# A change to a kernel

A Trainium2 kernel in raw Bass for eight cores. Each change is traced through the code before it is run; then its result is given, and at the end why.

## The inputs

The reference program's inputs, by name, type and shape, before any split over the cores:

~~~text
L0_attn_x: float32 [4, 4096, 1024]
L0_attn_Wqkv_w: float32 [3072, 1024]
L0_attn_Wqkv_b: float32 [3072]
L0_attn_out_w: float32 [1024, 1024]
L0_attn_out_b: float32 [1024]
L0_ffn_wqkv: float32 [2, 1024, 1536]
L0_ffn_q_scale: float32 [2, 64]
L0_ffn_k_scale: float32 [2, 64]
L0_ffn_wo: float32 [2, 512, 1024]
L0_ffn_ln_g: float32 [2, 1024]
L0_ffn_ln_b: float32 [2, 1024]
L0_ffn_w1: float32 [2, 1024, 5460]
L0_ffn_b1: float32 [2, 5460]
L0_ffn_w2: float32 [2, 2730, 1024]
L0_ffn_b2: float32 [2, 1024]
L1_attn_Wq: float32 [1024, 1024]
L1_attn_Wk: float32 [1024, 1024]
L1_attn_Wv: float32 [1024, 1024]
L1_ffn_weight: float32 [1024, 1024]
L1_ffn_gate_w: float32 [8, 1024]
L1_ffn_lora_U: float32 [8, 16, 1024]
L1_ffn_lora_V: float32 [8, 1024, 16]
~~~

## The kernel

This version passes the check below. Parts that the changes do not touch are left out, as marked.

~~~python
import contextlib
import numpy as np
import concourse.bass as bass
import concourse.mybir as mybir
from concourse.bass_utils import run_bass_kernel_spmd
F32 = mybir.dt.float32
BF16 = mybir.dt.bfloat16
AF = mybir.ActivationFunctionType
# ... lines 9 to 18 stand in the diff
XWN = 5
# ... lines 20 to 25 left out
    def up(self, event, by=1):
        self.count += by
        self.values[(self.name, event)] = self.count
        return self.sem, by
    def up16(self, event):
        return self.up(event, 16)
    def at(self, event):
        return self.sem, self.values.get((self.name, event), 1)
    def now(self):
        return self.sem, self.count
# ... lines 36 to 39 left out
    def wait_ge(self, sem, value):
        if self.met.get(sem.name, 0) < value:
            self.met[sem.name] = value
            self.engine.wait_ge(sem, value)
def chunks4(lo, hi, w=4):
    return [list(range(j, min(hi, j + w))) for j in range(lo, hi, w)]
# ... lines 46 to 59 left out
class Program:
    def __init__(self, nc, ctx, values):
        self.nc = nc
        E = ctx.enter_context
        def din(name, shape, dt=F32):
            return nc.dram_tensor(name, shape, dt, kind="ExternalInput").ap()
        def dint(name, shape, dt=F32):
            return nc.dram_tensor(name, shape, dt, kind="Internal").ap()
# ... lines 68 to 71 left out
        self.xin = din("xin", [NTOK, D])
# ... lines 73 to 77 left out
        self.mask_sp_d = din("mask_sp", [4, TIL, 640])
        self.tab4_d = din("tab4", [NT, TIL, 256])
# ... lines 80 to 98 left out
        self.w_qkvT_d = din("w_l0a_qkvT", [D, 3 * D])
# ... lines 100 to 106 stand in the diff
        self.z_d = dint("z_d", [NTOK, D])
        self.x2_d = dint("x2_d", [NTOK, D])
        self.w1_st = dint("w1_st", [2, D, 5460], BF16)
        self.w2_st = dint("w2_st", [2, 2730, D], BF16)
        self.XW = sb("XW", [TIL, XWN, D], F32)
        SMB = sb("SMB", [TIL, NTOK + 4 * D], BF16)
        self.frow_b = SMB[0:1, 0:NTOK]
        self.biasq_b = SMB[0:1, NTOK:NTOK + 3 * D]
        self.biaso_b = SMB[0:1, NTOK + 3 * D:NTOK + 4 * D]
# ... lines 116 to 134 left out
        a_tile = self.a_tile = sb("a_tile", [TIL, 4, D], BF16)
# ... lines 136 to 144 left out
        self.mask_base = sb("mask_base_s", [TIL, 640], BF16)
        self.maskcur = sb("maskcur", [TIL, 640], BF16)
# ... lines 147 to 165 left out
        self.tb_raw = PTA[:, 4096:6144].bitcast(F32).rearrange("p (a b) -> p a b", b=256)
# ... lines 167 to 189 left out
        self.S = {n: Sig(E(nc.semaphore(n)), n, values) for n in SIGNALS}
# ... lines 191 to 198 left out
def key_runs(j):
    runs = []
    off = 0
    for t in range(j - 4, j + 1):
# ... lines 203 to 205 left out
        else:
# ... lines 207 to 223 stand in the diff
        for a in range(8):
            for part in range(6):
                s = slice(part * 910, (part + 1) * 910)
                buf = p.w1g_buf[:, len(out) % 2, :, :].rearrange("p a b -> p (a b)")[:, 0:910]
                r = slice(a * TIL, (a + 1) * TIL)
                out.append((p.w_ffn_w1_d[l, r, s], buf, p.w1_st[l, r, s]))
        for a in range(22):
            w = 42 if a == 21 else TIL
            buf = p.w1g_buf[:, len(out) % 2, :, :].rearrange("p a b -> p (a b)")[0:w, 0:1024]
# ... lines 233 to 235 left out
def pool_program(p, e):
    S, w = p.S, Waiter(e)
# ... lines 238 to 247 left out
        e.dma_start(out=p.woT_res[:, a, :], in_=p.w_outT_d[r, :]).then_inc(*S["wres_in"].up16(("A", "o", a)))
# ... lines 249 to 263 stand in the diff
                n += 1
    stage_end(p, w, e, 1)
    for l in range(2):
# ... lines 267 to 271 left out
        for c in range(4):
            for nh in range(2):
                e.dma_start(out=p.wo_rhs(c, nh),
                            in_=p.w_ffn_wo_d[l, c * TIL:(c + 1) * TIL, nh * 512:(nh + 1) * 512]
# ... lines 276 to 285 stand in the diff
        e.dma_start(out=p.bet_cur[:], in_=p.bet_d[l]).then_inc(*S["scale_in"].up16(("bet", l)))
# ... lines 287 to 293 left out
    e.dma_start(out=p.mask_base[:, 0:256], in_=p.m1_base_d).then_inc(*S["cast_in"].up16("m1"))
    e.dma_start(out=p.maskcur[:, 0:256], in_=p.m1_sp_d).then_inc(*S["mask_in"].up16("m1"))
    for b in range(len(E_BLOCKS)):
        for ni in range(16):
            ring = ni % 2
            wd = p.w_l1q_d if ni < 8 else p.w_l1k_d
            if b or ni >= 2:
                w.wait_ge(*S["projected"].at(("E", b, ni - 2) if ni >= 2 else ("E", b - 1, 14 + ni)))
# ... lines 302 to 315 left out
def sync_program(p, e):
    S, w = p.S, Waiter(e)
    e.dma_start(out=p.fpart[:], in_=p.fpart_d).then_inc(*S["const_in"].up16("fpart"))
# ... lines 319 to 325 stand in the diff
                    ).then_inc(*S["x_in%d" % (j % XWN)].up16((tag, j)))
    def store_x(j, dst, tag, ready):
        w.wait_ge(*ready)
        e.dma_start(out=dst[j * TIL:(j + 1) * TIL, :], in_=p.XW[:, j % XWN, :]
                    ).then_inc(*S["x_out%d" % (j % XWN)].up16((tag, j)))
    loaded = set()
    pieces = staging(p)
    n = 0
# ... lines 334 to 349 stand in the diff
    w.wait_ge(*S["stage_out1"].now())
# ... lines 351 to 381 stand in the diff
        w.wait_ge(*S["y_out"].now())
# ... lines 383 to 386 left out
        out_d = p.xl2_d if l == 0 else p.z_d
        q_lo = Q_LO[l]
        blocks = ffn_blocks(l)
        for bi, tiles in enumerate(blocks):
            for ii, j in enumerate(tiles):
# ... lines 392 to 396 left out
                e.dma_start(out=p.XW[:, j % XWN, :], in_=p.y_d[j * TIL:(j + 1) * TIL, :]
                            ).then_inc(*S["x_in%d" % (j % XWN)].up16(("C", l, j)))
# ... lines 399 to 443 left out
        stage_end(p, w, e, 3 + 2 * l)
# ... lines 445 to 457 stand in the diff
    for k in range(XWN):
# ... lines 459 to 485 stand in the diff
    for k in range(XWN):
        w.wait_ge(*S["x_out%d" % k].now())
def pe_transposes(p, e, src, n):
    for c in range(n):
        out = p.PS_T[:, c * TIL:(c + 1) * TIL]
        last = e.transpose(out, src(c), p.identb[:])
    return last
def pe_program(p, e):
    S, w = p.S, Waiter(e)
# ... lines 495 to 498 left out
    for b, tiles in enumerate(A_BLOCKS):
        nb = len(tiles)
        cols = nb * TIL
        ring = b % 2
        lo = tiles[0] * TIL
        for ii, j in enumerate(tiles):
            w.wait_ge(*S["dve"].at(("A", b, ii, "norm")))
# ... lines 506 to 523 stand in the diff
                         start=(d == 0), stop=False)
            e.matmul(p.quad[k][:, 0:cols], p.biasq_b[:, ni * TIL:(ni + 1) * TIL], p.frow_b[:, lo:lo + cols],
                     start=False, stop=True).then_inc(*S["projected"].up(("A", b, ni)))
        if b == 0:
            w.wait_ge(*S["wres_in"].at(("A", "o", 7)))
        for ii, j in enumerate(tiles):
            for nh in range(2):
# ... lines 531 to 535 left out
                else:
                    w.wait_ge(*S["act_evicted"].at(("A", b, "v", g - 4)))
# ... lines 538 to 544 left out
        for ii, j in enumerate(tiles):
# ... lines 546 to 549 left out
        w.wait_ge(*S["dve"].at(("A", b, nb - 1, "ktok")))
        w.wait_ge(*S["dve"].at(("A", b, "v", 2 * nb - 2)))
        w.wait_ge(*S["act_evicted"].at(("A", b, "v", 2 * nb - 1)))
        def outputs(ii, j):
            w.wait_ge(*S["act_evicted"].at(("A", j, "o", 1)))
            if ii:
                w.wait_ge(*S["dve"].at(("A", j - 1, "oT")))
            pe_transposes(p, e, lambda c: p.o_tok[:, c * TIL:(c + 1) * TIL], 8
                          ).then_inc(*S["xposed"].up(("A", j, "o")))
            w.wait_ge(*S["dve"].at(("A", j, "oT")))
            if ii:
                w.wait_ge(*S["dve"].at(("A", j - 1, "ynorm")))
            for nh in range(2):
                for c in range(8):
                    e.matmul(p.PS_MM[:, nh, :], p.oT_t[:, c, :], p.woT_res[:, c, nh * 512:(nh + 1) * 512],
                             start=(c == 0), stop=False)
                e.matmul(p.PS_MM[:, nh, :], p.frow_b[:, j * TIL:(j + 1) * TIL],
                         p.biaso_b[:, nh * 512:(nh + 1) * 512], start=False, stop=True
# ... lines 568 to 574 stand in the diff
                    w.wait_ge(*S["dve"].at(("A", j - 1, "masked", g + 2)))
# ... lines 576 to 579 left out
                                  start=True, stop=True)
# ... lines 581 to 591 stand in the diff
                    e.matmul(out, p.sT_m[:, hh, :], p.v_blk[:, ii, h * 64:(h + 1) * 64], start=True, stop=False)
                    mm = e.matmul(out, p.qT_blk[o:o + 64, q, sl], p.state_sb[o:o + 64, q * 64:(q + 1) * 64],
                                  start=False, stop=True)
# ... lines 595 to 608 stand in the diff
        stage_end(p, w, e, 2 + 2 * l)
# ... lines 610 to 615 left out
def pe_ffn_attn(p, e, w, l):
    S = p.S
    q_lo = Q_LO[l]
    blocks = ffn_attn_blocks(l)
    kv_lo = blocks[0][0]
    def prep(j, free):
        w.wait_ge(*S["act_evicted"].at(("B", l, j, "h")))
        if free:
# ... lines 624 to 637 stand in the diff
            if ii == 0 and bi:
# ... lines 639 to 641 left out
            for part in range(3):
                if g >= 4:
                    bg = g - 4
                    sig = S["act_evicted"] if bg % 3 == 1 else S["dve"]
                    w.wait_ge(*sig.at(("B", l, tiles[bg // 3], bg % 3)))
# ... lines 647 to 650 left out
                mm.then_inc(*S["projected"].up(("B", l, j, part)))
                g += 1
        for ii, j in enumerate(tiles):
            w.wait_ge(*S["dve"].at(("B", l, bi, "qfb")))
            w.wait_ge(*S["dve"].at(prev))
# ... lines 656 to 661 left out
            prev = ("B", l, j, "kT")
# ... lines 663 to 665 left out
        for ii, j in enumerate(tiles):
# ... lines 667 to 684 left out
            for h in range(8):
# ... lines 686 to 691 left out
                prev = ("B", l, j, "PT", h)
# ... lines 693 to 703 left out
            prev = ("B", l, j, "oT")
# ... lines 705 to 711 left out
    S = p.S
    w.wait_ge(*S["scale_in"].at(("b2", l)))
    for bi, tiles in enumerate(ffn_blocks(l)):
        nb = len(tiles)
        cols = nb * TIL
        for ii, j in enumerate(tiles):
# ... lines 718 to 756 left out
def pe_l1_attn(p, e, w):
    S = p.S
    prev = None
    w.wait_ge(*S["wres_in"].at(("E", 7)))
    for b, tiles in enumerate(E_BLOCKS):
        nb = len(tiles)
        cols = nb * TIL
        ring = b % 2
        for ii, j in enumerate(tiles):
# ... lines 766 to 770 left out
            prev = ("E", j, "xhT")
        w.wait_ge(*S["dve"].at(prev))
        for ni in range(16):
# ... lines 774 to 776 left out
            elif ni >= 2:
                w.wait_ge(*S["act_evicted"].at(("E", b, "q", ni - 2)))
# ... lines 779 to 783 left out
            mm.then_inc(*S["projected"].up(("E", b, ni)))
        for ii, j in enumerate(tiles):
            for nh in range(2):
# ... lines 787 to 790 left out
                mm.then_inc(*S["projected"].up(("E", j, "v", nh)))
        w.wait_ge(*S["dve"].at(("E", tiles[-1], "v", 1)))
# ... lines 793 to 806 stand in the diff
# ... lines 807 to 813 left out
            for h in range(16):
# ... lines 815 to 817 left out
                w.wait_ge(*S["dve"].at(prev))
                pe_transposes(p, e, lambda c: p.Pm[:, c * TIL:(c + 1) * TIL], 2
# ... lines 820 to 826 stand in the diff
# ... lines 827 to 830 left out
                mm.then_inc(*S["attended"].up(("E", j, h)))
def pe_l1_ffn(p, e, w):
# ... lines 833 to 839 stand in the diff
        pe_transposes(p, e, lambda c: p.o_tok[:, c * TIL:(c + 1) * TIL], 8
                      ).then_inc(*S["xposed"].up(("F", j, "h")))
        w.wait_ge(*S["dve"].at(("F", j, "oT")))
# ... lines 843 to 845 left out
# ... lines 846 to 852 stand in the diff
# ... lines 853 to 856 left out
        prev = ("F", j, "loraT")
        w.wait_ge(*S["dve"].at(prev))
# ... lines 859 to 861 left out
def act_squares(p, e, w, src, col, ready, event):
    S = p.S
    w.wait_ge(*ready)
    w.wait_ge(*S["act_stat"].now())
    e.activation(p.junk[:, 0:src.shape[-1]], src, AF.Square, bias=0.0, scale=1.0,
                 accum_out=p.stat[:, col:col + 1]).then_inc(*S["act_stat"].up(event))
def act_sqrt(p, e, w, sl, event):
    S = p.S
    w.wait_ge(*S["dve"].at(event + ("var",)))
    e.activation(p.stat2[:, sl], p.stat[:, sl], AF.Sqrt, bias=0.0, scale=1.0
                 ).then_inc(*S["act_stat"].up(event + ("std",)))
def act_copy(p, e, out, src, scale=1.0):
    return e.activation(out, src, AF.Identity, bias=0.0, scale=scale)
def act_program(p, e):
    S, w = p.S, Waiter(e)
    w.wait_ge(*S["dve"].at("init"))
    for b, tiles in enumerate(A_BLOCKS):
# ... lines 879 to 889 stand in the diff
        for g in range(1, 2 * nb, 2):
            w.wait_ge(*S["projected"].at(("A", b, "v", g)))
            act_copy(p, e, p.v_blk[:, g // 2, 512:1024], p.quad[g % 4]
                     ).then_inc(*S["act_evicted"].up(("A", b, "v", g)))
        def evict_o(ii, j):
            for bank in range(2):
                w.wait_ge(*S["attended"].at(("A", j, 2 * bank + 1)))
                if ii:
                    w.wait_ge(*S["xposed"].at(("A", j - 1, "o")))
                act_copy(p, e, p.o_tok[:, bank * 512:(bank + 1) * 512], p.PS_O[:, bank, :]
                         ).then_inc(*S["act_evicted"].up(("A", j, "o", bank)))
        def norm_o(j):
            w.wait_ge(*S["act_stat"].now())
            for nh in range(2):
                w.wait_ge(*S["outproj"].at(("A", j, nh)))
# ... lines 905 to 915 stand in the diff
# ... lines 916 to 918 left out
    for b, tiles in enumerate(D_BLOCKS):
        for ii, j in enumerate(tiles):
            act_squares(p, e, w, p.A2W[:, j % 4, :], ii, S["a2_in%d" % (j % 4)].at(("D", j)), ("D", b, "sq", ii))
        act_sqrt(p, e, w, slice(0, len(tiles)), ("D", b))
# ... lines 923 to 927 left out
def act_ffn_attn(p, e, w, l):
    S = p.S
    q_lo = Q_LO[l]
    blocks = ffn_attn_blocks(l)
    kv_lo = blocks[0][0]
    def prep(j):
        if l == 0:
            act_squares(p, e, w, p.XW[:, j % XWN, :], 0, S["x_in%d" % (j % XWN)].at(("B", l, j)), ("B", l, j, "sq"))
            act_sqrt(p, e, w, slice(0, 1), ("B", l, j))
# ... lines 937 to 946 stand in the diff
            prep(j)
            w.wait_ge(*S["projected"].at(("B", l, j, 1)))
            if bi:
                w.wait_ge(*S["dve"].at(("B", l, bi - 1, "kfb")))
            act_copy(p, e, p.kraw[:, ii, :], p.quad[(ii * 3 + 1) % 4]).then_inc(*S["act_evicted"].up(("B", l, j, 1)))
        for side in range(2):
# ... lines 953 to 956 left out
            else:
                w.wait_ge(*S["act_evicted"].at(("B", l, tiles[-1], 1)))
                w.wait_ge(*S["dve"].at(("B", l, bi, "qfb")))
            w.wait_ge(*S["act_stat"].now())
            e.activation(p.junk2v[:, 0:nb, :], raw[:, 0:nb, :], AF.Square, bias=0.0, scale=1.0
                         ).then_inc(*S["act_stat"].up(("B", l, bi, "sq", side)))
# ... lines 963 to 965 left out
        for ii, j in enumerate(tiles):
# ... lines 967 to 982 left out
def act_ffn(p, e, w, l):
    S = p.S
    w.wait_ge(*S["const_in"].at(("b1g", l)))
    for bi, tiles in enumerate(ffn_blocks(l)):
        nb = len(tiles)
# ... lines 988 to 990 left out
        for ii, j in enumerate(tiles):
            act_squares(p, e, w, p.A2W[:, ii, :], ii, S["a2_in%d" % ii].at(("C", l, j)), ("C", l, bi, "sq", ii))
        act_sqrt(p, e, w, slice(0, nb), ("C", l, bi))
        for cc in range(22):
            wd = 42 if cc == 21 else TIL
            w.wait_ge(*S["projected"].at(("C", l, bi, cc)))
# ... lines 997 to 1002 left out
def act_l1_attn(p, e, w):
    S = p.S
    for b, tiles in enumerate(E_BLOCKS):
        nb = len(tiles)
        cols = nb * TIL
        for ii, j in enumerate(tiles):
            if b and ii == 0:
                w.wait_ge(*S["dve"].at(("E", j - 1, "x3")))
            act_squares(p, e, w, p.XW[:, j % XWN, :], ii, S["x_in%d" % (j % XWN)].at(("E", j)), ("E", b, "sq", ii))
# ... lines 1012 to 1018 stand in the diff
            w.wait_ge(*S["projected"].at(("E", b, ni)))
# ... lines 1020 to 1027 stand in the diff
                    w.wait_ge(*S["xposed"].at(("E", j, "P", h - 1)))
# ... lines 1029 to 1031 left out
            w.wait_ge(*S["attended"].at(("E", j, 15)))
            w.wait_ge(*S["dve"].at(("E", j, "inv", 15)))
            for h in range(16):
                act_copy(p, e, p.ynorm[:, h * 64:(h + 1) * 64], p.PS_O[:, h // 8, (h % 8) * 64:(h % 8 + 1) * 64],
                         p.stati[:, 40 + h:41 + h]).then_inc(*S["act_evicted"].up(("E", j, "o", h)))
# ... lines 1037 to 1039 left out
    S = p.S
    for b, tiles in enumerate(F_BLOCKS):
        if b:
            w.wait_ge(*S["dve"].at(("F", tiles[0] - 1, "x4")))
        for ii, j in enumerate(tiles):
            act_squares(p, e, w, p.XW[:, j % XWN, :], ii, S["x_in%d" % (j % XWN)].at(("F", j)), ("F", b, "sq", ii))
        act_sqrt(p, e, w, slice(0, len(tiles)), ("F", b))
        for ii, j in enumerate(tiles):
# ... lines 1048 to 1061 left out
    V = p.S["dve"]
# ... lines 1063 to 1075 left out
    V = p.S["dve"]
    e.reduce_sum(p.stat2[:, col:col + 1].unsqueeze(2), src.unsqueeze(1), axis=AX.X).then_inc(*V.up(None))
def dve_two_halves(p, e, w, squares, event):
    V = p.S["dve"]
# ... lines 1080 to 1090 left out
def dve_spread(p, e, dst, event, n=8):
    V = p.S["dve"]
# ... lines 1093 to 1096 left out
def dve_program(p, e):
    S, w = p.S, Waiter(e)
    V = S["dve"]
# ... lines 1100 to 1106 left out
    for b, tiles in enumerate(A_BLOCKS):
        nb = len(tiles)
        cols = nb * TIL
        ring = b % 2
        for ii, j in enumerate(tiles):
# ... lines 1112 to 1115 left out
        for ii, j in enumerate(tiles):
            e.tensor_scalar(p.a_tile[:, ii, :], p.XW[:, j % XWN, :], p.statm[:, ii:ii + 1], p.stati[:, ii:ii + 1],
                            op0=ALU.subtract, op1=ALU.mult).then_inc(*V.up(("A", b, ii, "norm")))
        for ii, j in enumerate(tiles):
            w.wait_ge(*S["xposed"].at(("A", b, ii, "x")))
            dve_spread(p, e, lambda h: p.xhT[:, ring, 4 * h:4 * h + 4, ii * TIL:(ii + 1) * TIL], ("A", b, ii, "xhT"))
        for ni in range(8, 16):
            w.wait_ge(*S["projected"].at(("A", b, ni)))
            e.tensor_copy(p.kT_blk[:, ni - 8, 0:cols], p.quad[ni % 4][:, 0:cols]).then_inc(*V.up(("A", b, "k", ni)))
        for g in range(0, 2 * nb, 2):
            w.wait_ge(*S["projected"].at(("A", b, "v", g)))
            e.tensor_copy(p.v_blk[:, g // 2, 0:512], p.quad[g % 4]).then_inc(*V.up(("A", b, "v", g)))
        for ii, j in enumerate(tiles):
# ... lines 1129 to 1131 left out
        def outputs(j):
            w.wait_ge(*S["xposed"].at(("A", j, "o")))
            dve_spread(p, e, lambda h: p.oT_t[:, 4 * h:4 * h + 4, :], ("A", j, "oT"))
        def finish(j):
            dve_two_halves(p, e, w, lambda nh: S["act_stat"].at(("A", j, "osq", nh)), ("A", j, "o"))
            V.up(("A", j, "ynorm"), 0)
            w.wait_ge(*V.now())
            e.tensor_tensor(p.XW[:, j % XWN, :], p.XW[:, j % XWN, :], p.ynorm[:], op=ALU.add
# ... lines 1140 to 1146 stand in the diff
                w.wait_ge(*V.now())
# ... lines 1148 to 1150 left out
                                ).then_inc(*V.up(("A", j, "masked", g)))
# ... lines 1152 to 1164 stand in the diff
        stage_end(p, w, e, 2 + 2 * l)
        dve_ffn(p, e, w, l)
        stage_end(p, w, e, 3 + 2 * l)
    for b, tiles in enumerate(D_BLOCKS):
        for ii, j in enumerate(tiles):
# ... lines 1170 to 1172 left out
        dve_var(p, e, w, slice(0, len(tiles)), S["act_stat"].at(("D", b, "sq", len(tiles) - 1)), ("D", b))
        for ii, j in enumerate(tiles):
# ... lines 1175 to 1178 left out
            w.wait_ge(*S["x_in%d" % (j % XWN)].at(("D", j)))
# ... lines 1180 to 1185 left out
def dve_ffn_attn(p, e, w, l):
    S, V = p.S, p.S["dve"]
    q_lo = Q_LO[l]
    blocks = ffn_attn_blocks(l)
    kv_lo = blocks[0][0]
    w.wait_ge(*S["const_in"].at(("qs4", l)))
    def prep(j):
        if l == 0:
            w.wait_ge(*S["x_in%d" % (j % XWN)].at(("B", l, j)))
# ... lines 1195 to 1201 stand in the diff
        w.wait_ge(*S["xposed"].at(("B", l, j, "h")))
        hr = p.hT_ring[:, j % 2, :].rearrange("p (a b) -> p a b", b=129)
        hp = p.hT_ring[:, (j + 1) % 2, :].rearrange("p (a b) -> p a b", b=129)
        if j - 2 >= kv_lo:
            w.wait_ge(*S["projected"].at(("B", l, j - 2, 2)))
        w.wait_ge(*V.now())
# ... lines 1208 to 1214 stand in the diff
        w.wait_ge(*V.now())
        for t4 in range(4):
            sc = p.qs4[:, (0 if t4 < 2 else 2) + t4 % 2, :].unsqueeze(1).broadcast_to([TIL, nb, 64])
            e.tensor_tensor(p.tb_f[:, 0:nb, t4 * 64:(t4 + 1) * 64], p.tb_raw[:, 0:nb, t4 * 64:(t4 + 1) * 64], sc,
                            op=ALU.mult).then_inc(*V.up(("B", l, bi, "tbf")))
        for ii, j in enumerate(tiles):
            prep(j)
            w.wait_ge(*S["projected"].at(("B", l, j, 0)))
            w.wait_ge(*V.now())
            e.tensor_copy(p.qraw[:, ii, :], p.quad[(ii * 3) % 4]).then_inc(*V.up(("B", l, j, 0)))
            w.wait_ge(*S["projected"].at(("B", l, j, 2)))
            e.tensor_copy(p.v_roll[:, j % 8, :], p.quad[(ii * 3 + 2) % 4]).then_inc(*V.up(("B", l, j, 2)))
        for side in range(2):
# ... lines 1228 to 1255 left out
            if bi and side == 0:
                w.wait_ge(*S["xposed"].at(("B", l, blocks[bi - 1][-1], "k")))
            e.tensor_tensor(fb[:, 0:nb, :], p.junk2v[:, 0:nb, :], p.junk3v[:, 0:nb, :], op=ALU.add
                            ).then_inc(*V.up(("B", l, bi, "qfb" if side == 0 else "kfb")))
        for ii, j in enumerate(tiles):
# ... lines 1261 to 1263 left out
            dve_spread(p, e, lambda h: p.kT_roll[:, :, (j % 8) * TIL:(j % 8 + 1) * TIL], ("B", l, j, "kT"), 4)
# ... lines 1265 to 1271 stand in the diff
            else:
                w.wait_ge(*S["cast_in"].at(("mask", l)))
            slots = [p.PS_S, p.PS_MM[:].rearrange("p a b -> p (a b)")]
            for h in range(8):
# ... lines 1276 to 1284 left out
                if h == 0 and j > q_lo:
                    w.wait_ge(*S["act_evicted"].at(("B", l, j - 1, "o", 7)))
# ... lines 1287 to 1302 left out
def dve_ffn(p, e, w, l):
    S, V = p.S, p.S["dve"]
    w.wait_ge(*S["const_in"].at(("b1g", l)))
    w.wait_ge(*S["scale_in"].at(("b2", l)))
    for bi, tiles in enumerate(ffn_blocks(l)):
        nb = len(tiles)
        cols = nb * TIL
        for ii, j in enumerate(tiles):
# ... lines 1311 to 1314 left out
        for ii, j in enumerate(tiles):
# ... lines 1316 to 1323 left out
            e.tensor_tensor(p.o_tok[:], p.junk[:], p.bet_cur[:], op=ALU.add).then_inc(*V.up(("C", l, j, "h")))
# ... lines 1325 to 1332 left out
        for half in range(2):
            for ti, j in enumerate(tiles):
                w.wait_ge(*S["outproj"].at(("C", l, bi, "b", half, ti)))
                w.wait_ge(*S["act_stat"].at(("C", l, bi, "sq", ti)))
                c = slice(half * 512, (half + 1) * 512)
                e.scalar_tensor_tensor(p.A2W[:, ti, c], p.quad[ti], p.fpart[:, j:j + 1], p.XW[:, j % XWN, c],
                                       op0=ALU.mult, op1=ALU.add).then_inc(*V.up(("C", l, bi, half, ti, "out")))
        w.wait_ge(*V.now())
def dve_l1_attn(p, e, w):
# ... lines 1342 to 1347 stand in the diff
        for ii, j in enumerate(tiles):
            w.wait_ge(*S["x_in%d" % (j % XWN)].at(("E", j)))
            dve_row_sum(p, e, w, p.XW[:, j % XWN, :], ii)
        w.wait_ge(*V.now())
        dve_var(p, e, w, slice(0, nb), S["act_stat"].at(("E", b, "sq", nb - 1)), ("E", b))
        for ii, j in enumerate(tiles):
            if ii:
                w.wait_ge(*S["act_evicted"].at(("E", j - 1, "h")))
            e.tensor_scalar(p.junk[:], p.XW[:, j % XWN, :], p.statm[:, ii:ii + 1], p.stati[:, ii:ii + 1],
                            op0=ALU.subtract, op1=ALU.mult).then_inc(*V.up(("E", b, "norm", ii)))
            w.wait_ge(*S["xposed"].at(("E", j, "h")))
            dve_spread(p, e, lambda h: p.xhT[:, ring, 4 * h:4 * h + 4, ii * TIL:(ii + 1) * TIL], ("E", j, "xhT"))
        for ni in range(8, 16):
            w.wait_ge(*S["projected"].at(("E", b, ni)))
# ... lines 1362 to 1364 left out
        for ii, j in enumerate(tiles):
            for nh in range(2):
                w.wait_ge(*S["projected"].at(("E", j, "v", nh)))
# ... lines 1368 to 1376 stand in the diff
                if h:
                    w.wait_ge(*S["act_gate"].at(("E", j, h - 1)))
                e.tensor_tensor(p.Sm[:, 0:256], p.PS_S[:, 0:256], mk[:, 0:256], op=ALU.add
# ... lines 1380 to 1386 left out
                if h:
                    w.wait_ge(*S["attended"].at(("E", j, h - 1)))
                e.tensor_copy(p.PT5[:, 0:2, :], p.PS_T[:, 0:256].rearrange("p (a b) -> p a b", b=TIL)
                              ).then_inc(*V.up(("E", j, "PT", h)))
            w.wait_ge(*S["act_evicted"].at(("E", j, "o", 15)))
# ... lines 1392 to 1408 left out
    S, V = p.S, p.S["dve"]
    for b, tiles in enumerate(F_BLOCKS):
        for ii, j in enumerate(tiles):
# ... lines 1412 to 1414 left out
        dve_var(p, e, w, slice(0, len(tiles)), S["act_stat"].at(("F", b, "sq", len(tiles) - 1)), ("F", b))
        for ii, j in enumerate(tiles):
# ... lines 1417 to 1442 left out
def build_once(values):
    nc = bass.Bass("TRN2", target_bir_lowering=False)
    with contextlib.ExitStack() as ctx:
        p = Program(nc, ctx, values)
        with nc.Block() as block:
            @block.sync
            def _(sync):
                sync_program(p, sync)
            @block.gpsimd
            def _(gpsimd):
                pool_program(p, gpsimd)
            @block.tensor
            def _(tensor):
                pe_program(p, tensor)
            @block.vector
            def _(vector):
                dve_program(p, vector)
            @block.scalar
            def _(scalar):
# ... lines 1462 to 1467 left out
def _rot_tables(t):
# ... lines 1469 to 1483 left out
    return np.concatenate([Aq, Bq, Ak, Bk], axis=1).astype(np.float32)
def _host_prep(L0_attn_x):
    B = L0_attn_x.shape[0]
    base = np.zeros((TIL, 640), np.float32)
    r = np.arange(TIL)[:, None]
    c = np.arange(640)[None, :]
    base[~((c >= r) & (c <= r + 512))] = NEG
# ... lines 1491 to 1501 stand in the diff
            for j in range(NT):
# ... lines 1503 to 1515 stand in the diff
            c1 = np.arange(256)[None, :]
            allowed = ((c1 >= 64) & (c1 <= 128 + r1) & (r1 < 64)) | \
# ... lines 1518 to 1526 stand in the diff
                              m1_base=m1b, m1_sp=m1s))
    return cores
def _host_consts():
    ident = np.eye(TIL, dtype=np.float32)
    causalT = np.triu(np.ones((TIL, TIL), np.float32))
    return dict(ident=ident, causalT=causalT)
def _host_weights(i):
    qs = np.asarray(i["L0_ffn_q_scale"], np.float32)
# ... lines 1535 to 1574 left out
def kernel(**inputs):
    x = np.asarray(inputs["L0_attn_x"], np.float32)
    B = x.shape[0]
    cores = _host_prep(x)
    consts = _host_consts()
    wmap = _host_weights(inputs)
# ... lines 1581 to 1588 stand in the diff
~~~

## The check

Each version is built for the chip and then run in the instruction-level simulator with its race detector on. The run must end, and the outputs must be finite and agree with the reference within bounds. A version can fail by a data race, a semaphore race, a deadlock, NaN or inf, wrong values, a read of memory that it has not written, or a refusal by the build. The simulator fills memory that was never written with NaN and refuses most reads of bytes that still belong to an earlier tile. The race detector takes semaphore waits and drains, with what follows from them, as order. Queue order serves between TensorE's matmuls and transposes, except in the row-tile case below; on another engine it does not order a compute instruction's write after an earlier compute instruction's read, whatever the distance. It also counts as data races, when nothing orders them, two engines on one PSUM bank and 32-partition quadrant, reads included; two matmuls from different row tiles of one tiling mode into one bank and quadrant; and two Pool instructions in which different Q7 cores both read or both write the same 16 partitions, the cores being counted from each operand's start partition. A wait on an engine's compute instruction covers its earlier compute instructions. Most reads of SBUF or PSUM bytes last written under another tensor's name are refused, padding included.

## Change 1, to the kernel above

~~~diff
--- before.py
+++ after.py
@@ -9,10 +9,10 @@
 ALU = mybir.AluOpType
 AX = mybir.AxisListType
 TIL = 128
-HALO = 2176
-OWN = 2048
-NT = (HALO + OWN) // TIL
-NTOK = HALO + OWN
+NT = 32
+NTOK = NT * TIL
+OUT_LO = 15
+X1_LO = 8
 D = 1024
 NEG = -1.0e30
 EPS = 1e-5
@@ -100,7 +100,7 @@
         self.b_qkv_d = din("b_l0a_qkv", [1, 3 * D])
         self.w_outT_d = din("w_l0a_outT", [D, D])
         self.b_out_d = din("b_l0a_out", [1, D])
-        self.xout = nc.dram_tensor("xout", [OWN, D], F32, kind="ExternalOutput").ap()
+        self.xout = nc.dram_tensor("xout", [(NT - OUT_LO) * TIL, D], F32, kind="ExternalOutput").ap()
         self.x1_d = dint("x1_d", [NTOK, D])
         self.y_d = dint("y_d", [NTOK, D])
         self.xl2_d = dint("xl2_d", [NTOK, D])
@@ -207,17 +207,19 @@
             runs.append([off, r, TIL])
         off += TIL
     return runs
+def qk_lo(b):
+    return 0 if A_BLOCKS[b][0] >= X1_LO else 8
 def parity_heads(g):
     return [2 * k + g % 2 for k in range(4 * (g // 2), 4 * (g // 2) + 4)]
 A_BLOCKS = chunks4(0, NT)
 def ffn_attn_blocks(l):
-    return chunks4(1 if l == 0 else 9, NT)
+    return chunks4(X1_LO if l == 0 else 12, NT)
 def ffn_blocks(l):
-    return chunks4(8 if l == 0 else 16, NT)
-Q_LO = (8, 16)
-D_BLOCKS = chunks4(16, NT)
-E_BLOCKS = chunks4(16, NT)
-F_BLOCKS = chunks4(17, NT)
+    return chunks4(Q_LO[l], NT)
+Q_LO = (12, OUT_LO)
+D_BLOCKS = chunks4(OUT_LO, NT)
+E_BLOCKS = chunks4(OUT_LO, NT)
+F_BLOCKS = chunks4(OUT_LO, NT)
 def staging(p):
     out = []
     for l in range(2):
@@ -249,15 +251,15 @@
     pieces = staging(p)
     n = 0
     for b in range(len(A_BLOCKS)):
-        for ni in range(16):
+        for ni in range(qk_lo(b), 16):
             ring = ni % 2
-            if b or ni >= 2:
-                w.wait_ge(*S["projected"].at(("A", b, ni - 2) if ni >= 2 else ("A", b - 1, 14 + ni)))
+            if b or ni >= 10:
+                w.wait_ge(*S["projected"].at(("A", b, ni - 2) if ni >= qk_lo(b) + 2
+                                             else ("A", b - 1, 14 + ni % 2)))
             e.dma_start(out=p.wqk_buf[:, ring, :, :],
                         in_=p.w_qkvT_d[:, ni * TIL:(ni + 1) * TIL].rearrange("(a p) b -> p a b", p=TIL)
                         ).then_inc(*S["wqk_in%d" % ring].up16(("A", b, ni)))
-            if n < len(pieces):
-                src, buf, _ = pieces[n]
+            for src, buf, _ in pieces[n:n + (2 if ni % 3 == 0 else 1)]:
                 if n >= 2:
                     w.wait_ge(*S["stage_out%d" % (n % 2)].at(n - 2))
                 e.dma_start(out=buf, in_=src).then_inc(*S["stage_in%d" % (n % 2)].up16(n))
@@ -276,10 +278,10 @@
                             ).then_inc(*S["wres_in"].up16(("B", l, "o", c, nh)))
         e.dma_start(out=p.mask_base[:], in_=p.mask_base_d).then_inc(*S["cast_in"].up16(("mask", l)))
         for j in range(Q_LO[l], NT):
-            if 17 <= j <= 20:
-                if j > 17:
+            if 15 <= j <= 18:
+                if j > 15:
                     w.wait_ge(*S["dve"].at(("B", l, j - 1, "masked", 7)))
-                e.dma_start(out=p.maskcur[:], in_=p.mask_sp_d[j - 17]).then_inc(*S["mask_in"].up16((l, j)))
+                e.dma_start(out=p.maskcur[:], in_=p.mask_sp_d[j - 15]).then_inc(*S["mask_in"].up16((l, j)))
         stage_end(p, w, e, 2 + 2 * l)
         e.dma_start(out=p.gam_cur[:], in_=p.gam_d[l]).then_inc(*S["scale_in"].up16(("gam", l)))
         w.wait_ge(*S["scale_in"].at(("gam", l)))
@@ -319,7 +321,7 @@
     w.wait_ge(*S["const_in"].at("fpart"))
     e.dma_start(out=p.causalT[:], in_=p.causalT_d).then_inc(*S["const_in"].up16("causalT"))
     def load_x(j, src, tag):
-        if j - XWN >= 0 and (tag, j - XWN) in loaded:
+        if (tag, j - XWN) in loaded and (tag != "A" or j - XWN >= X1_LO):
             w.wait_ge(*S["x_out%d" % (j % XWN)].at((tag, j - XWN)))
         loaded.add((tag, j))
         e.dma_start(out=p.XW[:, j % XWN, :], in_=src[j * TIL:(j + 1) * TIL, :]
@@ -334,16 +336,22 @@
     for j in range(XWN):
         load_x(j, p.xin, "A")
     for b, tiles in enumerate(A_BLOCKS):
-        for _ in range(16):
-            if n < len(pieces):
-                _, buf, dst = pieces[n]
+        for ni in range(qk_lo(b), 16):
+            for _, buf, dst in pieces[n:n + (2 if ni % 3 == 0 else 1)]:
                 w.wait_ge(*S["stage_in%d" % (n % 2)].at(n))
                 e.dma_start(out=dst, in_=buf).then_inc(*S["stage_out%d" % (n % 2)].up16(n))
                 n += 1
-        for j in tiles:
-            store_x(j, p.x1_d, "A", S["dve"].at(("A", j, "x1")))
-            if j + XWN < NT:
-                load_x(j + XWN, p.xin, "A")
+        for ii, j in enumerate(tiles):
+            if j >= X1_LO:
+                store_x(j, p.x1_d, "A", S["dve"].at(("A", j, "x1")))
+                if j + XWN < NT:
+                    load_x(j + XWN, p.xin, "A")
+            else:
+                w.wait_ge(*S["dve"].at(("A", b, ii, "norm")))
+                w.wait_ge(*S["act_stat"].at(("A", b, "sq", ii)))
+                e.dma_start(out=p.XW[:, j % XWN, :], in_=p.xin[(j + XWN) * TIL:(j + XWN + 1) * TIL, :]
+                            ).then_inc(*S["x_in%d" % (j % XWN)].up16(("A", j + XWN)))
+                loaded.add(("A", j + XWN))
     for k in range(XWN):
         w.wait_ge(*S["x_out%d" % k].now())
     w.wait_ge(*S["stage_out0"].now())
@@ -351,31 +359,30 @@
     stage_end(p, w, e, 1)
     for l in range(2):
         e.dma_start(out=p.qs4[:], in_=p.qs4_d[l]).then_inc(*S["const_in"].up16(("qs4", l)))
-        src, kv_lo = (p.x1_d, 1) if l == 0 else (p.xl2_d, 9)
+        src, kv_lo = (p.x1_d, X1_LO) if l == 0 else (p.xl2_d, 12)
         blocks = ffn_attn_blocks(l)
-        for bi, tiles in enumerate([[kv_lo - 1]] + blocks):
+        for bi, tiles in enumerate(blocks):
             if bi:
-                if bi > 1:
-                    w.wait_ge(*S["dve"].at(("B", l, bi - 2, "tbf")))
-                i0 = tiles[0]
-                e.dma_start(out=p.tb_raw[:, 0:len(tiles), :],
-                            in_=p.tab4_d[i0:i0 + len(tiles)].rearrange("a p b -> p a b")
-                            ).then_inc(*S["table_in"].up16((l, bi - 1)))
+                w.wait_ge(*S["dve"].at(("B", l, bi - 1, "tbf")))
+            i0 = tiles[0]
+            e.dma_start(out=p.tb_raw[:, 0:len(tiles), :],
+                        in_=p.tab4_d[i0:i0 + len(tiles)].rearrange("a p b -> p a b")
+                        ).then_inc(*S["table_in"].up16((l, bi)))
             for j in tiles:
                 if l == 0:
-                    if j - XWN >= kv_lo - 1:
+                    if j - XWN >= kv_lo:
                         w.wait_ge(*S["dve"].at(("B", l, j - XWN, "norm")))
                     e.dma_start(out=p.XW[:, j % XWN, :], in_=src[j * TIL:(j + 1) * TIL, :]
                                 ).then_inc(*S["x_in%d" % (j % XWN)].up16(("B", l, j)))
                 else:
-                    if j - 4 >= kv_lo - 1:
+                    if j - 4 >= kv_lo:
                         w.wait_ge(*S["act_evicted"].at(("B", l, j - 4, "h")))
                         if j - 4 >= Q_LO[l]:
                             w.wait_ge(*S["dve"].at(("B", l, j - 4, "y", 1)))
                     e.dma_start(out=p.A2W[:, j % 4, :], in_=src[j * TIL:(j + 1) * TIL, :]
                                 ).then_inc(*S["a2_in%d" % (j % 4)].up16(("B", l, j)))
             for j in tiles:
-                if j >= Q_LO[l] and bi:
+                if j >= Q_LO[l]:
                     w.wait_ge(*S["dve"].at(("B", l, j, "y", 1)))
                     e.dma_start(out=p.y_d[j * TIL:(j + 1) * TIL, :], in_=p.ynorm[:]
                                 ).then_inc(*S["y_out"].up16((l, j)))
@@ -445,13 +452,13 @@
     loaded.clear()
     def load_d(j):
         load_x(j, p.x1_d, "D")
-        if j - 4 >= 16:
+        if j - 4 >= OUT_LO:
             w.wait_ge(*S["dve"].at(("D", j - 4, "y")))
         e.dma_start(out=p.A2W[:, j % 4, :], in_=p.z_d[j * TIL:(j + 1) * TIL, :]
                     ).then_inc(*S["a2_in%d" % (j % 4)].up16(("D", j)))
-    for j in range(16, 20):
+    for j in range(OUT_LO, OUT_LO + 4):
         load_d(j)
-    for j in range(16, NT):
+    for j in range(OUT_LO, NT):
         store_x(j, p.x2_d, "D", S["dve"].at(("D", j, "x2")))
         if j + 4 < NT:
             load_d(j + 4)
@@ -459,27 +466,21 @@
         w.wait_ge(*S["x_out%d" % k].now())
     stage_end(p, w, e, 6)
     loaded.clear()
-    for j in range(16, 16 + XWN):
+    for j in range(OUT_LO, OUT_LO + XWN):
         load_x(j, p.x2_d, "E")
-    for j in range(16, NT):
-        if j >= 17:
-            store_x(j, p.z_d, "E", S["dve"].at(("E", j, "x3")))
+    for j in range(OUT_LO, NT):
+        store_x(j, p.z_d, "E", S["dve"].at(("E", j, "x3")))
         if j + XWN < NT:
-            if j == 16:
-                w.wait_ge(*S["dve"].at(("E", 0, "norm", 0)))
-                e.dma_start(out=p.XW[:, 21 % XWN, :], in_=p.x2_d[21 * TIL:22 * TIL, :]
-                            ).then_inc(*S["x_in%d" % (21 % XWN)].up16(("E", 21)))
-            else:
-                load_x(j + XWN, p.x2_d, "E")
+            load_x(j + XWN, p.x2_d, "E")
     for k in range(XWN):
         w.wait_ge(*S["x_out%d" % k].now())
     stage_end(p, w, e, 7)
     loaded.clear()
-    for j in range(17, 17 + XWN):
+    for j in range(OUT_LO, OUT_LO + XWN):
         load_x(j, p.z_d, "F")
-    for j in range(17, NT):
+    for j in range(OUT_LO, NT):
         w.wait_ge(*S["dve"].at(("F", j, "x4")))
-        e.dma_start(out=p.xout[(j - 17) * TIL:(j - 16) * TIL, :], in_=p.XW[:, j % XWN, :]
+        e.dma_start(out=p.xout[(j - OUT_LO) * TIL:(j - OUT_LO + 1) * TIL, :], in_=p.XW[:, j % XWN, :]
                     ).then_inc(*S["x_out%d" % (j % XWN)].up16(("F", j)))
         if j + XWN < NT:
             load_x(j + XWN, p.z_d, "F")
@@ -506,18 +507,21 @@
             if ii:
                 w.wait_ge(*S["dve"].at(("A", b, ii - 1, "xhT")))
             elif b:
-                w.wait_ge(*S["dve"].at(("A", tiles[0] - 1, "oT")))
+                w.wait_ge(*S["dve"].at(("A", tiles[0] - 1, "oT") if qk_lo(b - 1) == 0 else ("A", b - 1, 3, "ktok")))
             pe_transposes(p, e, lambda c: p.a_tile[:, ii, c * TIL:(c + 1) * TIL], 8
                           ).then_inc(*S["xposed"].up(("A", b, ii, "x")))
         w.wait_ge(*S["dve"].at(("A", b, nb - 1, "xhT")))
-        if b:
+        if b and qk_lo(b - 1) == 0:
             w.wait_ge(*S["dve"].at(("A", tiles[0] - 1, "ynorm")))
-        for ni in range(16):
+        elif b:
+            w.wait_ge(*S["dve"].at(("A", b - 1, "v", 6)))
+            w.wait_ge(*S["act_evicted"].at(("A", b - 1, "v", 7)))
+        for ni in range(qk_lo(b), 16):
             k = ni % 4
             w.wait_ge(*S["wqk_in%d" % (ni % 2)].at(("A", b, ni)))
             if ni >= 12:
                 w.wait_ge(*S["dve"].at(("A", b, "k", ni - 4)))
-            elif ni >= 4:
+            elif ni >= qk_lo(b) + 4:
                 w.wait_ge(*S["act_evicted"].at(("A", b, "q", ni - 4)))
             for d in range(8):
                 e.matmul(p.quad[k][:, 0:cols], p.wqk_buf[:, ni % 2, d, :], p.xhT[:, ring, d, 0:cols],
@@ -568,7 +572,7 @@
                          ).then_inc(*S["outproj"].up(("A", j, nh)))
         for ii, j in enumerate(tiles):
             sl = slice(ii * TIL, (ii + 1) * TIL)
-            for g in range(4):
+            for g in range(4 if j >= X1_LO else 0):
                 if g >= 2:
                     w.wait_ge(*S["dve"].at(("A", j, "masked", g - 2)))
                 elif ii:
@@ -581,11 +585,9 @@
                 mm.then_inc(*S["scored"].up(("A", j, g)))
                 w.wait_ge(*S["dve"].at(("A", j, "masked", g)))
                 if g == 0:
-                    if j:
-                        w.wait_ge(*S["dve"].at(("A", j - 1, "state")))
+                    w.wait_ge(*S["dve"].at(("A", j - 1, "state")))
+                    if j > X1_LO:
                         w.wait_ge(*S["act_evicted"].at(("A", j - 1, "o", 1)))
-                    else:
-                        w.wait_ge(*S["dve"].at("init"))
                 for hh, h in enumerate(parity_heads(g)):
                     q, o = h // 2, (h % 2) * 64
                     out = p.PS_O[:, h // 8, (h % 8) * 64:(h % 8 + 1) * 64]
@@ -595,14 +597,17 @@
                 mm.then_inc(*S["attended"].up(("A", j, g)))
             if j:
                 w.wait_ge(*S["dve"].at(("A", j - 1, "stacc")))
+            else:
+                w.wait_ge(*S["dve"].at("init"))
             for h in range(16):
                 q, o = h // 2, (h % 2) * 64
                 mm = e.matmul(p.PS_ST[o:o + 64, q * 64:(q + 1) * 64], p.ktok_blk[:, ii, h * 64:(h + 1) * 64],
                               p.v_blk[:, ii, h * 64:(h + 1) * 64], start=True, stop=True, tile_position=(0, o))
             mm.then_inc(*S["stated"].up(("A", j)))
-            if ii:
+            if ii and j >= X1_LO:
                 outputs(ii - 1, j - 1)
-        outputs(nb - 1, tiles[-1])
+        if tiles[0] >= X1_LO:
+            outputs(nb - 1, tiles[-1])
     stage_end(p, w, e, 1)
     for l in range(2):
         pe_ffn_attn(p, e, w, l)
@@ -624,14 +629,13 @@
             w.wait_ge(*free)
         pe_transposes(p, e, lambda c: p.o_tok[:, c * TIL:(c + 1) * TIL], 8
                       ).then_inc(*S["xposed"].up(("B", l, j, "h")))
-    prep(kv_lo - 1, None)
     w.wait_ge(*S["cast_in"].at(("mask", l)))
     w.wait_ge(*S["wres_in"].at(("B", l, "o", 3, 1)))
-    prev = ("B", l, kv_lo - 1, "hT")
+    prev = None
     for bi, tiles in enumerate(blocks):
         g = 0
         for ii, j in enumerate(tiles):
-            prep(j, S["dve"].at(prev))
+            prep(j, prev and S["dve"].at(prev))
             prev = ("B", l, j, "hT")
             w.wait_ge(*S["dve"].at(("B", l, j, "h")))
             hr = p.hT_ring[:, j % 2, :].rearrange("p (a b) -> p a b", b=129)
@@ -793,14 +797,12 @@
         w.wait_ge(*S["act_evicted"].at(("E", b, "q", 7)))
         w.wait_ge(*S["mask_in"].at("m1"))
         for ii, j in enumerate(tiles):
-            if j < 17:
-                continue
             inside = (j - 1) in tiles
             def scores(h):
                 q, o = h // 2, (h % 2) * 64
                 if h:
                     w.wait_ge(*S["dve"].at(("E", j, "masked", h - 1)))
-                elif j > 17:
+                elif j > OUT_LO:
                     w.wait_ge(*S["dve"].at(("E", j - 1, "masked", 15)))
                 for si in range(2):
                     sl = (j - 1 + si) % 4
@@ -820,7 +822,7 @@
                               ).then_inc(*S["xposed"].up(("E", j, "P", h)))
                 prev = ("E", j, "PT", h)
                 w.wait_ge(*S["dve"].at(prev))
-                if h == 0 and j > 17:
+                if h == 0 and j > OUT_LO:
                     w.wait_ge(*S["act_evicted"].at(("E", j - 1, "o", 15)))
                 for si in range(2):
                     vals = p.ktok_blk[:, (j - 1 + si) % 4, h * 64:(h + 1) * 64]
@@ -833,7 +835,7 @@
     S = p.S
     prev = None
     w.wait_ge(*S["wres_in"].at(("F", "V")))
-    for j in range(17, NT):
+    for j in range(OUT_LO, NT):
         w.wait_ge(*S["act_evicted"].at(("F", j, "h")))
         if prev:
             w.wait_ge(*S["dve"].at(prev))
@@ -846,7 +848,7 @@
         for d in range(8):
             mm = e.matmul(p.PS_S[:, 0:TIL], p.oT_t[:, d, :], p.U_buf[:, d, :], start=(d == 0), stop=(d == 7))
         mm.then_inc(*S["projected"].up(("F", j)))
-        if j > 17:
+        if j > OUT_LO:
             w.wait_ge(*S["dve"].at(("F", j - 1, "ynorm")))
         for nh in range(2):
             for d in range(8):
@@ -879,11 +881,11 @@
         nb = len(tiles)
         cols = nb * TIL
         if b:
-            w.wait_ge(*S["dve"].at(("A", tiles[0] - 1, "x1")))
+            w.wait_ge(*S["dve"].at(("A", tiles[0] - 1, "x1") if qk_lo(b - 1) == 0 else ("A", b - 1, 3, "norm")))
         for ii, j in enumerate(tiles):
             act_squares(p, e, w, p.XW[:, j % XWN, :], ii, S["x_in%d" % (j % XWN)].at(("A", j)), ("A", b, "sq", ii))
         act_sqrt(p, e, w, slice(0, nb), ("A", b))
-        for ni in range(8):
+        for ni in range(qk_lo(b), 8):
             w.wait_ge(*S["projected"].at(("A", b, ni)))
             act_copy(p, e, p.qT_blk[:, ni, 0:cols], p.quad[ni % 4][:, 0:cols], p.cst[:, 0:1]
                      ).then_inc(*S["act_evicted"].up(("A", b, "q", ni)))
@@ -905,11 +907,12 @@
                 e.activation(p.junk[:, nh * 512:(nh + 1) * 512], p.PS_MM[:, nh, :], AF.Square, bias=0.0, scale=1.0,
                              accum_out=p.stat[:, 8 + nh:9 + nh]).then_inc(*S["act_stat"].up(("A", j, "osq", nh)))
             act_sqrt(p, e, w, slice(8, 9), ("A", j, "o"))
-        for ii, j in enumerate(tiles):
-            evict_o(ii, j)
-            if ii:
-                norm_o(j - 1)
-        norm_o(tiles[-1])
+        if tiles[0] >= X1_LO:
+            for ii, j in enumerate(tiles):
+                evict_o(ii, j)
+                if ii:
+                    norm_o(j - 1)
+            norm_o(tiles[-1])
     stage_end(p, w, e, 1)
     for l in range(2):
         act_ffn_attn(p, e, w, l)
@@ -937,10 +940,9 @@
             w.wait_ge(*S["dve"].at(("B", l, j, "norm")))
         else:
             w.wait_ge(*S["a2_in%d" % (j % 4)].at(("B", l, j)))
-        if j >= kv_lo:
+        if j > kv_lo:
             w.wait_ge(*S["xposed"].at(("B", l, j - 1, "h")))
         act_copy(p, e, p.o_tok[:], p.A2W[:, j % 4, :]).then_inc(*S["act_evicted"].up(("B", l, j, "h")))
-    prep(kv_lo - 1)
     for bi, tiles in enumerate(blocks):
         nb = len(tiles)
         for ii, j in enumerate(tiles):
@@ -1012,7 +1014,7 @@
         act_sqrt(p, e, w, slice(0, nb), ("E", b))
         for ii, j in enumerate(tiles):
             w.wait_ge(*S["dve"].at(("E", b, "norm", ii)))
-            if j > 16:
+            if j > OUT_LO:
                 w.wait_ge(*S["xposed"].at(("E", j - 1, "h")))
             act_copy(p, e, p.o_tok[:], p.junk[:]).then_inc(*S["act_evicted"].up(("E", j, "h")))
         for ni in range(8):
@@ -1020,8 +1022,6 @@
             act_copy(p, e, p.qT_blk[:, ni, 0:cols], p.PS_MM[:, ni % 2, 0:cols], p.cst[:, 0:1]
                      ).then_inc(*S["act_evicted"].up(("E", b, "q", ni)))
         for ii, j in enumerate(tiles):
-            if j < 17:
-                continue
             for h in range(16):
                 w.wait_ge(*S["dve"].at(("E", j, "max", h)))
                 if h:
@@ -1140,7 +1140,7 @@
                             ).then_inc(*V.up(("A", j, "x1")))
             w.wait_ge(*V.now())
         for ii, j in enumerate(tiles):
-            for g in range(4):
+            for g in range(4 if j >= X1_LO else 0):
                 w.wait_ge(*S["scored"].at(("A", j, g)))
                 if g:
                     w.wait_ge(*S["attended"].at(("A", j, g - 1)))
@@ -1152,13 +1152,15 @@
             w.wait_ge(*S["stated"].at(("A", j)))
             e.tensor_tensor(p.state_acc[:], p.state_acc[:], p.PS_ST[:], op=ALU.add).then_inc(*V.up(("A", j, "stacc")))
             w.wait_ge(*V.now())
-            w.wait_ge(*S["attended"].at(("A", j, 3)))
+            if j >= X1_LO:
+                w.wait_ge(*S["attended"].at(("A", j, 3)))
             e.tensor_copy(p.state_sb[:], p.state_acc[:]).then_inc(*V.up(("A", j, "state")))
-            if ii:
+            if ii and j >= X1_LO:
                 outputs(j - 1)
                 finish(j - 1)
-        outputs(tiles[-1])
-        finish(tiles[-1])
+        if tiles[0] >= X1_LO:
+            outputs(tiles[-1])
+            finish(tiles[-1])
     stage_end(p, w, e, 1)
     for l in range(2):
         dve_ffn_attn(p, e, w, l)
@@ -1195,7 +1197,7 @@
             dve_row_sum(p, e, w, p.XW[:, j % XWN, :], 0)
             w.wait_ge(*V.now())
             dve_var(p, e, w, slice(0, 1), S["act_stat"].at(("B", l, j, "sq")), ("B", l, j))
-            if j - 4 >= kv_lo - 1:
+            if j - 4 >= kv_lo:
                 w.wait_ge(*S["act_evicted"].at(("B", l, j - 4, "h")))
             e.tensor_scalar(p.A2W[:, j % 4, :], p.XW[:, j % XWN, :], p.statm[:, 0:1], p.stati[:, 0:1],
                             op0=ALU.subtract, op1=ALU.mult).then_inc(*V.up(("B", l, j, "norm")))
@@ -1208,7 +1210,6 @@
         dve_spread(p, e, lambda h: hr[:, 4 * h:4 * h + 4, 1:129], ("B", l, j, "hT"))
         w.wait_ge(*V.now())
         e.tensor_copy(hr[:, :, 0:1], hp[:, :, 128:129]).then_inc(*V.up(("B", l, j, "h")))
-    prep(kv_lo - 1)
     for bi, tiles in enumerate(blocks):
         nb = len(tiles)
         w.wait_ge(*S["table_in"].at((l, bi)))
@@ -1265,7 +1266,7 @@
         for ii, j in enumerate(tiles):
             if j < q_lo:
                 continue
-            special = 17 <= j <= 20
+            special = 15 <= j <= 18
             mk = p.maskcur if special else p.mask_base
             if special:
                 w.wait_ge(*S["mask_in"].at((l, j)))
@@ -1342,6 +1343,8 @@
     S, V = p.S, p.S["dve"]
     w.wait_ge(*S["cast_in"].at("m1"))
     w.wait_ge(*S["mask_in"].at("m1"))
+    e.memset(p.a_tile[:, 0:2, :], 0.0).then_inc(*V.up("no_prev"))
+    w.wait_ge(*V.now())
     for b, tiles in enumerate(E_BLOCKS):
         nb = len(tiles)
         ring = b % 2
@@ -1368,9 +1371,7 @@
                 e.tensor_copy(p.ktok_blk[:, j % 4, nh * 512:(nh + 1) * 512], p.PS_MM[:, nh, :]
                               ).then_inc(*V.up(("E", j, "v", nh)))
         for ii, j in enumerate(tiles):
-            if j < 17:
-                continue
-            mk = p.maskcur if j == 17 else p.mask_base
+            mk = p.maskcur if j == OUT_LO else p.mask_base
             for h in range(16):
                 w.wait_ge(*S["scored"].at(("E", j, h)))
                 w.wait_ge(*V.now())
@@ -1491,11 +1492,9 @@
     cores = []
     for b in range(B):
         for h in range(2):
-            s = h * OWN
-            lo = s - HALO
-            pad = max(0, -lo)
+            pad = OUT_LO * TIL if h == 0 else 0
             xsl = np.zeros((NTOK, D), np.float32)
-            xsl[pad:] = np.asarray(L0_attn_x[b, max(0, lo):s + OWN], np.float32)
+            xsl[pad:] = np.asarray(L0_attn_x[b, 0:NTOK - pad], np.float32)
             frow = np.zeros((1, NTOK), np.float32)
             frow[0, pad:] = 1.0
             fpart = np.zeros((TIL, NT), np.float32)
@@ -1503,13 +1502,13 @@
                 fpart[:, j] = (j * TIL + np.arange(TIL)) >= pad
             msp = np.zeros((4, TIL, 640), np.float32)
             for q in range(4):
-                lj = (17 + q) * TIL
+                lj = (OUT_LO + q) * TIL
                 cut = pad - lj + 512
                 m = base.copy()
-                if cut > 0:
+                if pad and cut > 0:
                     m[:, 0:cut] += NEG
                 msp[q] = m
-            tglob = np.arange(NTOK, dtype=np.float64) + (s - HALO)
+            tglob = np.arange(NTOK, dtype=np.float64) - pad
             tab = _rot_tables(tglob).reshape(NT, TIL, 256)
             m1b = np.zeros((TIL, 256), np.float32)
             r1 = np.arange(TIL)[:, None]
@@ -1518,9 +1517,8 @@
                       ((c1 >= 128) & (c1 <= 128 + r1) & (r1 >= 64))
             m1b[~allowed] = NEG
             m1s = m1b.copy()
-            cut1 = pad - 2048
-            if cut1 > 0:
-                m1s[:, 0:cut1] += NEG
+            if pad:
+                m1s[:, 0:TIL] += NEG
             cores.append(dict(xin=np.ascontiguousarray(xsl), frow=frow,
                               fpart=fpart, mask_base=base, mask_sp=msp,
                               tab4=np.ascontiguousarray(tab),
@@ -1581,8 +1579,9 @@
     nc = build_nc()
     in_maps = [dict(c, **consts, **wmap) for c in cores]
     res = run_bass_kernel_spmd(nc, in_maps, core_ids=list(range(8)))
-    out = np.zeros((B, 2 * OWN, D), np.float32)
-    for ci in range(8):
-        b, h = ci // 2, ci % 2
-        out[b, h * OWN:(h + 1) * OWN] = res.results[ci]["xout"]
+    out = np.zeros((B, NTOK, D), np.float32)
+    n0 = NTOK - OUT_LO * TIL
+    for b in range(B):
+        out[b, 0:n0] = res.results[2 * b]["xout"]
+        out[b, n0:] = res.results[2 * b + 1]["xout"][2 * n0 - NTOK:]
     return out
~~~

### Trace

**Step 1, the hunks in order.**
- Constants: NT=32, NTOK=4096, OUT_LO=15, X1_LO=8. `xout` becomes 17 tiles.
- `qk_lo(b)`: 8 for A blocks 0 and 1, else 0. B starts at 8 and 12, Q_LO=(12,15), D/E/F start at 15.
- Pool: `wqk_buf` loop starts at `qk_lo(b)`; staging takes one or two pieces per trip; special masks on tiles 15..18.
- Sync: `load_x` guard, staging loop, A tiles below 8 not stored, B loses its tile `kv_lo-1`, new D/E/F ranges.
- PE: A waits depend on `qk_lo(b-1)`; the g loop and `outputs` are skipped below tile 8; the first B `prep` goes; E/F bounds.
- ACT: matching A waits, skipped `evict_o`/`norm_o`, B/E bounds.
- DVE: skipped g loop, conditional `attended` wait, skipped `outputs`/`finish`, first `prep` removed, `a_tile[:, 0:2, :]` memset in E, E mask.
- Host: pad 1920 for h=0 and 0 for h=1, masks, output join.

**Step 2, host join.** n0 = 4096-1920 = 2176. Core 0 supplies rows 0..2175. Core 1's xout begins at row 1920, and its slice from 2·2176-4096 = 256 begins at 2176 and holds 1920 rows. Shapes agree.

**Step 3, halo.** Do core 1's kept tiles, 17 onward, still see exact data? E tile 17, rows under 64, allows `c1 >= 64`, so it needs tile 16 rows 64 on. With the 512-wide window and the shift before the FFN these need tile 12 from row 63, and its shifted neighbour row 62. Layer 0 then reaches tile 8 row 61, shifted row 60. Row 0 of tiles 8 and 12, whose predecessor is no longer prepared, is not needed. For core 0, tile 15 has cut = 1920-1920+512 = 512, which masks all four earlier tiles; tile 18 has cut 128. The trimmed ranges suffice for core 1's kept tiles.

**Step 4, first shift column.** `hr[:, :, 0:1]` is copied from `hp[:, :, 128:129]`. At j=8, hp is ring slot 1. Is that unwritten? The earlier version began at j=0, also reading slot 1 before any spread, so an initial write must exist, but its line is left out. In layer 1, j=12 reads slot 1 left by layer 0's tile 31, which is finite. Nothing printed points to a failure.

**Step 5, staging.** Pieces: 2·(48+22) = 140 from the printed loops. Blocks 0 and 1 take ni=8..15, with extras at 9, 12, 15: 11 each. Blocks 2..7 take 16+6 = 22 each. The total is 22+132 = 154, enough. Pool and Sync use the same `ni % 3` rule, so they agree. Piece n waits for `stage_out` of n-2, so each ring has one in flight. Sync's tile waits in block b need nothing from Pool's block b+1, so no cycle appears here.

**Step 6, wqk ring.** b=0: ni=8,9 free, ni=10 waits projected 8. b=1: ni=8 is below 10, so it waits (A,0,14); ni=9 waits 15. b=2: ni=0 waits (A,1,14). Every named event exists.

**Step 7, XW reuse.** Below tile 8, tile j+5 overwrites slot j%5 after `("A", b, ii, "norm")` and `("A", b, "sq", ii)`. These cover DVE's later read and ACT's read; the row sum comes earlier on DVE. Tile 13 finds (A,8) loaded, 8 >= X1_LO, and waits for its store. The slots are protected.

**Step 8, PE in A.** For b=1, banks are released by "v" 6 and 7 of block 0, and the transposes by "ktok". For b=2, `qk_lo(1)` is 8, so the same waits apply. `PS_ST` at j=1 waits `stacc` of 0; at j=0 it waits "init".

**Step 9, the state update on DVE.** The removed g loop carried waits. What orders the remaining instructions for j<8? The DVE trip is now:
- `w.wait_ge(*S["stated"].at(("A", j)))`
- `e.tensor_tensor(p.state_acc[:], p.state_acc[:], p.PS_ST[:], op=ALU.add)`, increment "stacc"
- `w.wait_ge(*V.now())`
- `e.tensor_copy(p.state_sb[:], p.state_acc[:])`, increment "state"

Then `if ii and j >= X1_LO` is false, and the next trip begins.

Take j=0 then j=1. Call the dve count at stacc(0) s; state(0) raises it to s+1. The copy at j=0 reads `state_acc`. Trip 1 runs no g iteration, so the `w.wait_ge(*V.now())` inside that loop does not execute. DVE waits only for stated(1), then writes `state_acc`.

Does stated(1) imply state(0)? PE at j=1 skips its g loop, and with it `w.wait_ge(*S["dve"].at(("A", j - 1, "state")))`. It waits only for `("A", j - 1, "stacc")`, value s. Its 16 matmuls into `PS_ST` may therefore finish, and stated(1) arrive, before state(0) raises the count to s+1. No other path leads from that copy to the add.

So the read of `state_acc` by the copy and its write by the next add are unordered. The check says DVE queue order does not order a write after an earlier read. The Trainium skill's Vector engine page describes a start-to-start drain between DVE ops but warns that it is not a data-visibility fence, so it cannot be cited as an order here.

**Step 10, extent of that hazard.** The pair recurs at 1→2, 2→3, then 4→5, 5→6, 6→7. At 3→4 the next block's norm work depends on other waits, some on left-out lines. At 7→8 the g loop returns: PE waits state(7) before attended(8,0), which DVE awaits before its later groups, so the add at 8 is ordered. For tiles above 8 the same wait holds. `state_sb` itself is safe: the copy at j+1 follows `V.now()`, covering state(j).

**Step 11, remaining places.** ACT's block-1 wait on (A,0,3,"norm") covers the statistics DVE used. In B, `prev` starts None and `prep` accepts a false `free`. Layer 1 tile 15 reaches key tile 11, slot 3 of the eight-slot rolls, last filled by layer 0's tile 27: finite, masked on core 0 and unneeded on core 1. In E, tile 15 has no predecessor. `a_tile[:, 0:2, :]` is zeroed and awaited on DVE before the block; the lines that select it are left out. On core 0, m1_sp masks the first 128 columns. The E loads now always wait for the matching x_out.

**Step 12, weighing.** Geometry, staging and XW reuse hold on the printed lines. The finding that stands is step 9: removing the score groups for tiles 0..7 also removed both routes by which the `state_sb` copy preceded the next accumulation. The pair is met in A block 0, before any later doubt could matter, on every core. The forecast is a reported data race on `state_acc` between the tensor_copy of tile 0 and the tensor_tensor of tile 1.

Verdict before the run: it fails with a data race (chance of passing: 7 in 100).

### Result

The version passed the check.

## Why change 1 passed

A near version produced NaN or inf:

~~~text
NonfiniteError: w1_st has 16384 nan elements, 12.5%
~~~

From that version to this one:

~~~diff
--- before.py
+++ after.py
@@ -260,6 +260,5 @@
                         in_=p.w_qkvT_d[:, ni * TIL:(ni + 1) * TIL].rearrange("(a p) b -> p a b", p=TIL)
                         ).then_inc(*S["wqk_in%d" % ring].up16(("A", b, ni)))
-            if n < len(pieces):
-                src, buf, _ = pieces[n]
+            for src, buf, _ in pieces[n:n + (2 if ni % 3 == 0 else 1)]:
                 if n >= 2:
                     w.wait_ge(*S["stage_out%d" % (n % 2)].at(n - 2))
@@ -338,7 +337,6 @@
         load_x(j, p.xin, "A")
     for b, tiles in enumerate(A_BLOCKS):
-        for _ in range(qk_lo(b), 16):
-            if n < len(pieces):
-                _, buf, dst = pieces[n]
+        for ni in range(qk_lo(b), 16):
+            for _, buf, dst in pieces[n:n + (2 if ni % 3 == 0 else 1)]:
                 w.wait_ge(*S["stage_in%d" % (n % 2)].at(n))
                 e.dma_start(out=dst, in_=buf).then_inc(*S["stage_out%d" % (n % 2)].up16(n))
~~~

The change cuts the A-phase trips that carry weight staging, so staging could run out of trips. `staging` makes 2·(48+22) = 140 pieces. `qk_lo` leaves 8 trips in blocks 0 and 1 and 16 in the other six: 112.

At one piece per trip, 28 pieces are never copied: the last 6 of layer 1's `w1_st` and all 22 of its `w2_st`. The 42 pieces of layer 1's `w1_st` that do arrive fill a=0..6, so row block a=7 stays unwritten. That is one eighth of the rows, which matches "12.5%"; 16384 is 128·128, likely one 128-column load over 1024 rows.

The slice `pieces[n:n + (2 if ni % 3 == 0 else 1)]` gives 11 pieces in each short block and 22 in each full one: 154, enough for 140. Pool and Sync use the same `ni` range and slice, so each block's loads and stores pair, and Sync issues its stores before that block's tile waits. The kernel before the change had 33 tiles, nine blocks and 144 single-piece trips, which protected it.

The deciding rule is the check's: memory that was never written is filled with NaN, so a load of unwritten DRAM brings NaN.

The trace in hindsight. Step 12's forecast was wrong. Step 9 noted that no printed wait puts `e.tensor_copy(p.state_sb[:], p.state_acc[:])` of tile 0 before the next tile's add into `state_acc`, and step 12 forecast a reported race from it, leaving 7 in 100 for a pass. The run reported none. Read literally, the check's stated rule would flag that pair, so result and rule disagree here; no printed line resolves it, and why it was not reported stays open. The Trainium skill says VectorE's queue is strict FIFO and that its drain is not a data-visibility fence; it settles no write after an earlier read. A chip is not run.

The passing version still has this pair. Before the change, every tile ran the g loop, with its `w.wait_ge(*V.now())` and PE's wait on "state".

Step 5 reached the place that mattered and its count, 154 against 140, is right. Step 12 then ranked step 9 above it as decisive.

To carry over. When a change shortens a loop that also carries unrelated work, such as staging copies, count trips times pieces per trip against the total on both queues, and find which bytes a shortfall leaves unwritten.
